# A change to a kernel

A Trainium2 kernel in raw Bass. Each change is traced through the code before it is run; then its result is given, and at the end why.

## The inputs

From the reference program:

~~~python
kernel_name = 'mk_hybrid_d1_jaxref_r8_9e6b59'
~~~

The reference program's inputs, by name, type and shape:

~~~text
L0_attn_a_x: float32 [8, 256, 256]
L0_attn_a_w_qkv: float32 [256, 768]
L0_attn_a_w_out: float32 [256, 256]
L0_attn_a_q_gain: float32 [16]
L0_attn_b_key: float32 [2, 256, 256]
L0_attn_b_value: float32 [2, 256, 256]
L0_attn_b_Wqkv: float32 [768, 256]
L0_attn_b_Wproj: float32 [256, 256]
L0_attn_b_bproj: float32 [256]
L0_ffn_router_w: float32 [256, 64]
L0_ffn_router_bias: float32 [64]
L0_ffn_wg: float32 [64, 256, 64]
L0_ffn_wu: float32 [64, 256, 64]
L0_ffn_wd: float32 [64, 64, 256]
L0_ffn_swg: float32 [2, 256, 256]
L0_ffn_swu: float32 [2, 256, 256]
L0_ffn_swd: float32 [2, 256, 256]
~~~

## The kernel

This version passes the check below. Parts that the changes do not touch are left out, as marked.

~~~python
from contextlib import ExitStack
import numpy as np
import concourse.bass as bass
from concourse import mybir
F32 = mybir.dt.float32
BF16 = mybir.dt.bfloat16
I32 = mybir.dt.int32
U32 = mybir.dt.uint32
ALU = mybir.AluOpType
ACT = mybir.ActivationFunctionType
AX = mybir.AxisListType
P = 128
B, S, D = 8, 256, 256
NT = B * S // P
TB = S // P
GT = 4
GROUPS = NT // GT
KC = D // P
H, HD = 16, 16
VW = 32
E, FF, K = 64, 64, 4
SH = 512
SC = SH // P
TERMS = [(0, 0), (0, 1), (1, 0), (1, 1), (0, 2), (2, 0)]
KR = len(TERMS) * HD
KM = KR + 24
NTILE = B * S * K // P + E
SLOTS = NTILE * P
EPS_LN, EPS_UNIT = 1e-5, 1e-6
GRING = 2 * TB * K
PAIRS = NTILE // 2
FIXED = PAIRS // 2
RING, XRING, YRING, FRING, GROUP = 4, 8, 4, 20, 4
# ... lines 34 to 39 stand in the diff
    def __call__(self, run, count):
        value = count + run * self.per_run
        return self.sem, (max(value, 0) if isinstance(value, int) else value)
def pipeline(eng, items, depth, unroll, step):
    first = 2 * depth
    loops = (items - first) // unroll
    flags = lambda s: [0 <= s - d < items for d in range(depth + 1)]
    for s in range(first):
        step(s, s % unroll, flags(s))
    with eng.Fori(0, loops) as i:
        for j in range(unroll):
            step(i * unroll + (first + j), (first + j) % unroll, [True] * (depth + 1))
    for s in range(first + loops * unroll, items + depth):
        step(s, s % unroll, flags(s))
def build(nc, t):
    with ExitStack() as ctx:
        def sb(name, shape, dt=F32):
            return ctx.enter_context(nc.sbuf_tensor(name, shape, dt))
        def signal(name, per_run=0):
            return Signal(ctx.enter_context(nc.semaphore(name)), per_run)
        X = sb("X", [P, NT, D])
        stats = sb("stats", [P, NT, 6])
        mv = sb("mv", [P, NT, 2])
        ve = sb("ve", [P, NT])
        rstd = sb("rstd", [P, NT])
        bstats = sb("bstats", [P, TB, 6])
        bmv = sb("bmv", [P, TB, 2])
        bve = sb("bve", [P, TB])
        brstd = sb("brstd", [P, TB])
        bsd = sb("bsd", [P, TB])
        bshift = sb("bshift", [P, TB])
        mhalf = sb("mhalf", [P, NT])
        xn = sb("xn", [P, TB, D])
        xt = sb("xt", [P, KC, S])
        ident = sb("ident", [P, P])
        cb = sb("cb", [P, 5 * P], BF16)
        identb, mask_s, mask_t, ltri, onesb = (cb[:, i * P:(i + 1) * P] for i in range(5))
        hot = sb("hot", [P, H])
        mparts = sb("mparts", [P, 2, TB, 24], BF16)
        negmax = sb("negmax", [P, 2, S], BF16)
        rotm = sb("rotm", [P, P])
        headsum = sb("headsum", [P, 32])
        tables = sb("tables", [P, 1024])
        headsel = tables[:, 0:512].rearrange("p (c n) -> p c n", c=2 * KC)
        cs = tables[:, 512:1024].rearrange("p (a n) -> p a n", a=2)
        gain = sb("gain", [P, KC])
        weights = [sb(f"weights{r}", [P, 2048]) for r in range(2)]
        wqk = [w[:, 0:1024].rearrange("p (c n) -> p c n", c=KC) for w in weights]
        wv = [w[:, 1024:1536].rearrange("p (c n) -> p c n", c=KC) for w in weights]
        wo = [w[:, 1536:2048].rearrange("p (c n) -> p c n", c=KC) for w in weights]
        bproj = sb("bproj", [P, D])
        rw = sb("rw", [P, KC, E])
        rb = sb("rb", [P, E])
        iot = sb("iot", [P, E])
# ... lines 94 to 103 left out
        v_all = big[:, 0:NT * D].rearrange("p (i h d) -> p i h d", i=NT, h=H)
# ... lines 105 to 108 left out
        qs = [arena[:, 4096 * i:4096 * i + 2048].bitcast(BF16).rearrange("p (h n) -> p h n", h=H) for i in range(3)]
        ks = [arena[:, 4096 * i + 2048:4096 * i + 4096].bitcast(BF16).rearrange("p (h n) -> p h n", h=H) for i in range(3)]
# ... lines 111 to 130 left out
        vb = [tmp[:, 4096 + 1024 * i:5120 + 1024 * i].rearrange("p (t h w) -> p t h w", t=TB, h=H) for i in range(3)]
# ... lines 132 to 135 left out
        mx = tmp[:, 8704:8736].rearrange("p (t h) -> p t h", h=H)
# ... lines 137 to 179 left out
        ps = [ctx.enter_context(nc.psum_tensor(f"ps{i}", [P, 512], F32)) for i in range(8)]
# ... lines 181 to 196 left out
        s1_done, mx_ready, mT_done = signal("s1_done", 128), signal("mx_ready", 128), signal("mT_done", 16)
# ... lines 198 to 211 left out
        slot_ready, tef_ready, teT_done, te_ready = signal("slot_ready", 4), signal("tef_ready", 1), signal("teT_done", 1), signal("te_ready", 1)
        zeroed, scattered = signal("zeroed"), signal("scattered", 16 * NT * K)
        gu_done, sth_ready, sga_ready, sg_ready = signal("gu_done", 16), signal("sth_ready", 16), signal("sga_ready", 16), signal("sg_ready", 16)
        sd_done, sx_added = signal("sd_done", 8), signal("sx_added", 8)
        fixed_in = [signal(f"fixed_in{i}", 80 * len(range(i, FGROUPS, FSLOTS))) for i in range(FSLOTS)]
        over_in = [signal(f"over_in{i}", 64 * FIXED // RING) for i in range(RING)]
        xd_in = [signal(f"xd_in{i}", 16 * PAIRS // XRING) for i in range(XRING)]
        y_out = [signal(f"y_out{i}", 16 * PAIRS // YRING) for i in range(YRING)]
        eT_done, ext_ready, egu_done, eth_ready = (signal(n, PAIRS) for n in ("eT_done", "ext_ready", "egu_done", "eth_ready"))
        eg_ready, eh_ready, ed_done, ya_ready, yv_ready = (signal(n, PAIRS) for n in ("eg_ready", "eh_ready", "ed_done", "ya_ready", "yv_ready"))
        y_zeroed = signal("y_zeroed")
        g_in = [signal(f"g_in{i}", 16 * NT * K // GRING) for i in range(GRING)]
        g_used = signal("g_used", NT * K)
        bstat_done, baggr_done = signal("bstat_done"), signal("baggr_done")
        bve_ready, bsd_ready, brstd_ready, stored = signal("bve_ready"), signal("bsd_ready"), signal("brstd_ready"), signal("stored")
        FIRST = ("ident", "wqk0", "wv0")
        SECOND = ("gain", "headsum", "headsel", "rotm", "cs")
        CONSTS = [(cload, "cload"), (ident[:, :], "ident"), (rotm[:, :], "rotm"), (headsum[:, :], "headsum"), (headsel, "headsel"),
                  (cs, "cs"), (gain[:, :], "gain"), (bproj[:, :], "bproj"), (rw[:, :, :], "rw"),
                  (rb[:, :], "rb"), (iot[:, :], "iot"), (jcol[:, :], "jcol"), (swg[:, :, :], "swg"),
                  (swu[:, :, :], "swu"), (swd[:, :, :], "swd")]
        for r in range(2):
            CONSTS += [(wqk[r], f"wqk{r}"), (wv[r], f"wv{r}"), (wo[r], f"wo{r}")]
        LATER = 16 * (len(CONSTS) - len(FIRST) - len(SECOND) - 1)
        x_tiles = t["x"].rearrange("b (t p) d -> p (b t) d", p=P)
        out_tiles = t["out"].rearrange("b (t p) d -> p (b t) d", p=P)
        parts = t["parts"]
        xd, yd = t["xd"], t["yd"]
        epsu = sb("epsu", [P, 1])[:, :]
        bias_added, stat_a = signal("bias_added"), signal("stat_a", 2 * B)
        yT1_done, yt1_ready, op1_done, x1_added = (signal(n) for n in ("yT1_done", "yt1_ready", "op1_done", "x1_added"))
        stat_b, settled = signal("stat_b"), signal("settled")
        pairk_ready, msum_ready = signal("pairk_ready", GROUPS), signal("msum_ready", GROUPS)
        cum0, cum_half, disp = signal("cum0"), signal("cum_half", GROUPS), signal("disp")
        disp_base = [0]
        block = ctx.enter_context(nc.Block())
        barriers = {}
        def barrier(e, name):
            barriers[name] = barriers.get(name, 0) + 1
            e.drain().then_inc(phase_end.sem, 1)
            e.wait_ge(phase_end.sem, 3 * barriers[name])
        def down_bank(j, half):
            return ps[4 + j % 2 * 2 + half]
        def over_pair(m):
            return m // 2 + m % 2 * (FIXED // 2)
        def rows_of(table, s):
            first_row = (s // 2 if s % 2 == 0 else FIXED + over_pair(s // 2)) * 2 * P
            return table[first_row:first_row + 2 * P, :].rearrange("(t p) d -> p t d", p=P)
        def load_fixed(e, g):
            i, e0 = g % FSLOTS, 2 * GROUP * g
            gu = gu_slot[i].rearrange("p (e n) -> p e n", e=2 * GROUP)
            dn = down_slot[i].rearrange("p (m a n) -> p m a n", m=GROUP, a=2)
            e.dma_start(gu, t["we"][e0:e0 + 2 * GROUP, :, 0:4 * FF].rearrange("e p n -> p e n")).then_inc(fixed_in[i].sem, 16)
            down = t["we"][e0:e0 + 2 * GROUP, :, 4 * FF:].rearrange("(m t) (a f) n -> t a f m n", t=2, a=2)
# ... lines 266 to 272 stand in the diff
        def turn_bank(r, b):
            return ps[7] if b >= TB else ps[b if r == 0 else 2 + b]
        def rank_bank(r, g):
            return ps[6] if g else ps[1 if r == 0 else 4]
        @block.sync
        def _(sp):
            source = {name: dst for dst, name in CONSTS}
            def load_x(q):
                sp.dma_start(X[:, q * NT // 4:(q + 1) * NT // 4, :], x_tiles[:, q * NT // 4:(q + 1) * NT // 4, :]).then_inc(x_in[q].sem, 16)
            load_x(0)
            for name in FIRST:
                sp.dma_start(source[name], t[name]).then_inc(consts_in.sem, 16)
            load_x(1)
            for name in SECOND:
                sp.dma_start(source[name], t[name]).then_inc(heads_in.sem, 16)
            load_x(2)
            load_x(3)
            sp.dma_start(cload, t["cload"][:, 2048:]).then_inc(cload_in.sem, 16)
            for dst, name in CONSTS:
                if name not in FIRST + SECOND + ("cload",):
                    sp.dma_start(dst, t[name]).then_inc(later_in.sem, 16)
            def clear_tiles(b):
                n = NTILE // B
                sp.dma_start(xd.rearrange("(p a) d -> p a d", a=NTILE)[:, bass.ds(b * n, n), :],
                             zero[:, :].rearrange("p (a d) -> p a d", a=1).broadcast_to([P, n, D])).then_inc(zeroed.sem, 16)
            sp.wait_ge(setup_done.sem, 2)
            for r in range(2):
                def store_parts(b):
                    sp.wait_ge(*p3_ready(r, b + 1))
                    dst = parts[b].rearrange("s q n -> (s q) n").rearrange("(d k h) n -> h d k n", d=HD, h=8)
                    for h8 in range(8):
                        sp.dma_start(dst[h8], pt[b % 2][HD * h8:HD * h8 + HD].rearrange("p s (c n) -> p (s c) n", c=4)
                                     ).then_inc(parts_stored[b % 2].sem, 16)
                def load_stack(b):
                    for side, dst in ((0, qs[b % 3]), (1, ks[b % 3])):
                        for n, term in enumerate(TERMS):
                            src = parts[b].rearrange("s q n -> (s q) n").rearrange("(d k h) n -> k d h n", d=HD, h=H)[term[side] * 2 + side]
                            sp.dma_start(dst[HD * n:HD * n + HD, :, :], src).then_inc(stack_in[b % 3].sem, 16)
                sp.wait_ge(*hot_ready(r, 1))
                for i in range(1, 3):
                    sp.dma_start(ks[i][KR:KM, :, :], ks[0][KR:KM, :, :]).then_inc(hot_ready.sem, 16)
                for b in range(B):
                    store_parts(b)
                    if b == 2:
                        sp.wait_ge(cast_done.sem, 1)
                    if b in (2, 4):
                        sp.wait_ge(*parts_stored[b // 2 - 1](r, 128))
                        load_stack(b // 2 - 1)
                for i in range(2):
                    sp.wait_ge(*parts_stored[i](r, 128 * B // 2))
                for b in range(2, B):
                    if b >= 3:
                        sp.wait_ge(*s2_done(r, (b - 2) * H))
                    load_stack(b)
# ... lines 327 to 339 left out
                sp.wait_ge(*s2_done(r, B * H))
# ... lines 341 to 362 left out
        def _(pool):
            pool.memset(mhalf[:, :], -0.5).then_inc(vpad.sem, 1)
            pool.wait_ge(vpad.sem, 1)
            for r in range(2):
                def mark_heads(i):
                    pool.tensor_copy(ks[i][KR:KM, :, :], hot[KR:KM, :].rearrange("p (h o) -> p h o", o=1).broadcast_to([KM - KR, H, S])
# ... lines 369 to 448 left out
                        pv = pool.value_load(te[0:1, over_pair(s // 2):over_pair(s // 2) + 1], min_val=0, max_val=EMPTY)
                        pool.dma_start(xpair[i], rows_of(xd, s), cond=(pv & 127) < E).then_inc(xd_in[i].sem, 16)
                def store_over(s):
                    pv = pool.value_load(te[0:1, over_pair(s // 2):over_pair(s // 2) + 1], min_val=0, max_val=EMPTY)
                    pool.wait_ge(*ya_ready(r, s + 1))
                    pool.wait_ge(*yv_ready(r, s + 1))
                    pool.dma_start(rows_of(yd, s), ypair[s % YRING], cond=(pv & 127) < E).then_inc(y_out[s % YRING].sem, 16)
                pool.wait_ge(*te_ready(r, 1))
                pool.wait_ge(*scattered(r, 16 * NT * K))
                pool.wait_ge(y_zeroed.sem, 16 * B)
                for s in range(XRING):
                    load_rows(s)
                for s in range(PAIRS):
                    if s + XRING < PAIRS:
                        pool.wait_ge(*eT_done(r, s + 1))
                        load_rows(s + XRING)
                    if s >= 3 and s % 2 == 0:
                        store_over(s - 3)
                store_over(PAIRS - 3)
                store_over(PAIRS - 1)
                for i in range(YRING):
                    pool.wait_ge(*y_out[i](r, 16 * PAIRS // YRING))
                for b in range(B):
                    for m in range(TB * K):
                        n = b * TB * K + m
                        if n >= GRING:
                            pool.wait_ge(*g_used(r, n - GRING + 1))
                        pool.indirect_dma_start(gring[n % GRING], None, yd[:, :],
                                                bass.IndirectOffsetOnAxis(ap=slot[:, b * TB + m % TB, m // TB:m // TB + 1], axis=0)
                                                ).then_inc(g_in[n % GRING].sem, 16)
        @block.tensor
        def _(pe):
            pe.wait_ge(consts_in.sem, 16 * len(FIRST))
            def late_in(run, b, half):
                pe.wait_ge(*sg_ready(run, 2 * b + half))
                for w, bank in ((swg, ps[4]), (swu, ps[5])):
                    for j in range(2):
                        ch = half * 2 + j
                        for c in range(KC):
                            mm = pe.matmul(bank[:, j * S:(j + 1) * S], w[:, c, ch * P:(ch + 1) * P],
                                           xnt_all[:, c, b * S:b * S + S], start=(c == 0), stop=(c == KC - 1))
                mm.then_inc(gu_done.sem, 1)
            def late_out(run, b):
                pe.wait_ge(*sg_ready(run, 2 * b + 2))
                pe.wait_ge(*sx_added(run, b))
                for tt in range(TB):
                    for ch in range(SC):
                        mm = pe.matmul(ps[6][:, tt * D:(tt + 1) * D], late_g[(b - EARLY) % 2][:, ch, tt * P:(tt + 1) * P],
                                       swd[:, ch, :], start=(ch == 0), stop=(ch == SC - 1))
                mm.then_inc(sd_done.sem, 1)
            for r in range(2):
                if r == 1:
                    barrier(pe, "pe")
                def scores(b, h):
# ... lines 503 to 510 stand in the diff
                        mm = pe.matmul(bank[:, at:at + keys], qs[i][0:KR, h, tt * P:(tt + 1) * P],
                                       ks[i][0:KR, h, 0:keys], start=True, stop=True)
                    mm.then_inc(s1_done.sem, 1)
                def project_step(s, i, has):
                    if has[0]:
                        pe.wait_ge(*xn_ready(r, s * 2 + 2))
                        pe.wait_ge(*xt_ready(r, s))
                        for tt in range(TB):
                            for c in range(KC):
                                mm = pe.transpose(ps[0][:, c * S + tt * P:c * S + tt * P + P],
                                                  xn[:, tt, c * P:(c + 1) * P], ident[:, :])
                        mm.then_inc(xT_done.sem, 1)
                    if has[1] and r == 0:
                        if isinstance(s, int) and s == 1:
                            pe.wait_ge(heads_in.sem, 16 * len(SECOND))
                        pe.wait_ge(sq_ready.sem, s)
                        pe.wait_ge(nrm_ready.sem, s - 1)
                        for c in range(2 * KC):
                            mm = pe.matmul(ps[4][32 * c:32 * c + 32, 0:S], headsum[:, :], sq[:, c * S:(c + 1) * S],
                                           start=True, stop=True)
                        mm.then_inc(ss_done.sem, 1)
                    if has[0]:
                        pe.wait_ge(*xt_ready(r, s + 1))
                        for side in range(2):
                            pe.wait_ge(*qk_raw(r, s * 2))
                            for j in range(2):
                                col = side * D + j * P
                                for c in range(KC):
                                    mm = pe.matmul(ps[1 + side][:, j * S:(j + 1) * S], wqk[r][:, c, col:col + P],
                                                   xt[:, c, :], start=(c == 0), stop=(c == KC - 1))
                            mm.then_inc(qk_done.sem, 1)
                    if has[1] and r == 0:
                        pe.wait_ge(rinv_ready.sem, s)
                        pe.wait_ge(qn_ready.sem, (s - 1) * 3)
                        for c in range(2 * KC):
                            mm = pe.matmul(ps[5 + c // 2 * 2][:, c % 2 * S:c % 2 * S + S], headsel[:, c, :], rinv,
                                           start=True, stop=True)
                        mm.then_inc(spread_done.sem, 1)
                        if isinstance(s, int) and s == B:
                            pe.wait_ge(cast_done.sem, 1)
                            pe.wait_ge(later_in.sem, LATER)
                            pe.wait_ge(*qk_raw(r, 2 * B))
                            scores(0, 0)
                            scores(0, 1)
                    if has[0]:
                        pe.wait_ge(*v_out(r, s))
                        for tt in range(TB):
                            for c in range(KC):
                                mm = pe.matmul(ps[3][:, tt * D:(tt + 1) * D], xt[:, c, tt * P:(tt + 1) * P],
                                               wv[r][:, c, :], start=(c == 0), stop=(c == KC - 1))
                        mm.then_inc(v_done.sem, 1)
                    if has[1] and r == 0:
                        pe.wait_ge(qn_ready.sem, s * 3)
                        pe.wait_ge(rope_ready.sem, (s - 1) * 2)
                        for side in range(2):
                            mm = pe.matmul(ps[6][:, side * S:(side + 1) * S], rotm[:, :],
                                           qf[1 - i][:, side * 512:side * 512 + S], start=True, stop=True)
                        mm.then_inc(rot_done.sem, 1)
                if r == 0:
                    pipeline(pe, B, 2, 2, project_step)
                    pe.wait_ge(rope_ready.sem, 2 * B)
                    pe.wait_ge(nrm_ready.sem, B)
                else:
                    late_in(0, EARLY, 0)
                    late_in(0, EARLY, 1)
                    late_out(0, EARLY)
                    for b in range(B):
                        if b in (2, 3):
# ... lines 579 to 587 stand in the diff
                        pe.wait_ge(*neg_spread(r, b * 2 + h // 8 + 1))
                    if h == 0 and b < 3:
                        pe.wait_ge(*hot_ready(r, 1 if b == 0 else 33))
                    if b == 0 and h == 0:
                        pe.wait_ge(*v_out(r, B))
                    pe.wait_ge(*exp_ready(r, b * H + h - 1))
                    bank = ps[2 + h % 2]
                    for kb in range(TB):
                        q0 = kb * P if causal(r) else 0
                        mm = pe.matmul(bank[:, kb * S:kb * S + S - q0], ks[i][0:KM, h, kb * P:(kb + 1) * P],
                                       qs[i][0:KM, h, q0:S], start=True, stop=not causal(r))
                        if causal(r):
                            mm = pe.matmul(bank[:, kb * S:kb * S + P], identb, mask_t, start=False, stop=True)
                    mm.then_inc(s2_done.sem, 1)
                def weigh(b, g, kb):
                    if kb == 0:
                        if g == 0:
                            pe.wait_ge(*vb_ready(r, b + 1))
                        pe.wait_ge(*exp_ready(r, b * H + 4 * g + 4))
                        pe.wait_ge(*ot_ready(r, b * 4 + g - 1))
                    q0 = kb * P if causal(r) else 0
                    for j in range(4):
                        h = 4 * g + j
                        mm = pe.matmul(ps[4][32 * j:32 * j + VW, g % 2 * S + q0:g % 2 * S + S], vb[b % 3][:, kb, h, :],
                                       prob[h % 8][:, kb * S:kb * S + S - q0], start=(kb == 0), stop=(kb == TB - 1))
                    if kb == TB - 1:
                        mm.then_inc(pv_done.sem, 1)
                def turn_group(b, g):
                    pe.wait_ge(*ot_ready(r, b * 4 + g + 1))
                    pe.wait_ge(*y_ready(r, b * 4 + g))
                    if r == 0 and g == 0:
                        pe.wait_ge(yt_ready.sem, b)
                    for tt in range(TB):
                        mm = pe.transpose(ps[6][:, tt * P:(tt + 1) * P], ot[g % 2][:, tt * P:(tt + 1) * P], ident[:, :])
                    mm.then_inc(oT_done.sem, 1)
                def turn_output(b):
                    pe.wait_ge(*y_ready(r, b * 4 + 4))
                    for tt in range(TB):
                        for c in range(KC):
                            mm = pe.transpose(ps[6][:, c * S + tt * P:c * S + tt * P + P],
                                              yrow[:, tt * D + c * P:tt * D + (c + 1) * P], ident[:, :])
                    mm.then_inc(yT_done.sem, 1)
                def output(b):
                    pe.wait_ge(yt_ready.sem, b + 1)
                    pe.wait_ge(*neg_out(r, min(2 * b + 4, 2 * B)))
                    for tt in range(TB):
                        for c in range(KC):
                            mm = pe.matmul(ps[7][:, tt * D:(tt + 1) * D], yt[:, c * S + tt * P:c * S + tt * P + P],
                                           wo[r][:, c, :], start=(c == 0), stop=(c == KC - 1))
                    mm.then_inc(op_done.sem, 1)
                def turn_maxima(b, q):
                    pe.wait_ge(*lo_ready(r, b * 2 + q + 1))
                    pe.wait_ge(*neg_out(r, b * 2 + q))
                    if r == 0 and q == 0:
# ... lines 642 to 678 left out
                for s in range(B + 2):
                    first, second, third = s < B, 1 <= s <= B, s >= 2
                    for h in range(H + 1):
                        if first and h < H and s * H + h >= early_scores:
                            scores(s, h)
                        if second and h < H:
# ... lines 685 to 701 left out
                        if s == B and h == 0 and r == 0:
                            pe.wait_ge(*mx_ready(r, B * H))
# ... lines 704 to 736 left out
                def shared_in(s, half):
# ... lines 738 to 741 left out
                    for w, bank in ((swg, ps[half]), (swu, ps[2 + half])):
                        for j in range(2):
                            ch = half * 2 + j
                            for c in range(KC):
                                mm = pe.matmul(bank[:, j * S:(j + 1) * S], w[:, c, ch * P:(ch + 1) * P],
                                               xnt_all[:, c, s * S:s * S + S], start=(c == 0), stop=(c == KC - 1))
                    mm.then_inc(gu_done.sem, 1)
                def shared_out(s):
                    pe.wait_ge(*sg_ready(r, s * 2 + 2))
                    pe.wait_ge(*sx_added(r, s))
# ... lines 752 to 825 left out
        def _(act):
# ... lines 827 to 837 left out
            for r in range(2):
# ... lines 839 to 872 left out
                def mark_heads(i):
                    copy(ks[i][KR:KM, :, :], hot[KR:KM, :].rearrange("p (h o) -> p h o", o=1).broadcast_to([KM - KR, H, S])
# ... lines 875 to 931 left out
                def exponent(b, h):
                    act.wait_ge(*s2_done(r, b * H + h + 1))
# ... lines 934 to 940 left out
                for s in range(B + 2):
                    first, second, third = s < B, 1 <= s <= B, s >= 2
                    for h in range(H):
# ... lines 944 to 1021 left out
        def _(dve):
# ... lines 1023 to 1051 left out
                for m in terms:
                    k, tt = m // TB, m % TB
                    dve.wait_ge(*g_in[i * TB * K + m](run, 16 * (b // 2 + 1) if isinstance(b, int) else (b - i + 2) * 8))
                    if k:
                        dve.wait_ge(*g_used(run, b * TB * K + (m - 1)))
                        settle()
                    at = bass.ds(b * TB + tt, 1)
                    xr = X[:, at, :].rearrange("p a d -> p (a d)")
                    dve.scalar_tensor_tensor(out=xr, in0=gring[i * TB * K + m], scalar=comb[:, at, k:k + 1].rearrange("p a o -> p (a o)"),
                                             in1=xr, op0=ALU.mult, op1=ALU.add).then_inc(g_used.sem, 1)
            def batch_norm(b):
                dve.wait_ge(*g_used(0, (b + 1) * TB * K))
                settle()
                for tt in range(TB):
                    dve.bn_stats(bstats[:, tt, :], X[:, bass.ds(b * TB + tt, 1), :].rearrange("p a d -> p (a d)")).then_inc(bstat_done.sem, 1)
                dve.wait_ge(bstat_done.sem, (b + 1) * TB)
                settle()
                for tt in range(TB):
                    dve.bn_aggr(bmv[:, tt, :], bstats[:, tt, :]).then_inc(baggr_done.sem, 1)
                dve.wait_ge(baggr_done.sem, (b + 1) * TB)
                settle()
                dve.wait_ge(bsd_ready.sem, b)
                dve.tensor_scalar(bve[:, :], bmv[:, :, 1], EPS_LN, None, ALU.add).then_inc(bve_ready.sem, 1)
            def batch_scale(b):
                dve.wait_ge(bsd_ready.sem, b + 1)
                dve.wait_ge(*xn_ready(1, b * TB))
                dve.reciprocal(brstd[:, :], bsd[:, :]).then_inc(brstd_ready.sem, 1)
                dve.wait_ge(brstd_ready.sem, 2 * b + 1)
                settle()
                dve.scalar_tensor_tensor(out=bshift[:, :], in0=bmv[:, :, 0], scalar=-1.0, in1=brstd[:, :],
                                         op0=ALU.mult, op1=ALU.mult).then_inc(brstd_ready.sem, 1)
            def split_rest(b):
                dve.wait_ge(*p1_ready(1, b + 1))
                dve.wait_ge(*p2_ready(1, b))
                dve.wait_ge(*p3_ready(1, b))
                dve.tensor_tensor(res, qr[b % 2], pt[b % 2][:, 0, :], ALU.subtract).then_inc(res_ready.sem, 1)
            def split_last(b):
                dve.wait_ge(*p2_ready(1, b + 1))
                dve.tensor_tensor(pt[b % 2][:, 2, :], res, pt[b % 2][:, 1, :], ALU.subtract).then_inc(p3_ready.sem, 1)
            def late_gate(run, b, half):
                dve.wait_ge(*sth_ready(run, 2 * b + half + 1))
                dve.scalar_tensor_tensor(out=late_th[half], in0=late_th[half], scalar=1.0, in1=ps[4][:, :],
                                         op0=ALU.add, op1=ALU.mult).then_inc(sga_ready.sem, 1)
                dve.wait_ge(*sga_ready(run, 2 * b + half + 1))
                settle()
                dve.scalar_tensor_tensor(out=late_g[(b - EARLY) % 2][:, 2 * half:2 * half + 2, :].rearrange("p c n -> p (c n)"),
                                         in0=late_th[half], scalar=0.5, in1=ps[5][:, :],
                                         op0=ALU.mult, op1=ALU.mult).then_inc(sg_ready.sem, 1)
            def late_add(run, b):
                dve.wait_ge(*sd_done(run, b + 1))
                xb = X[:, b * TB:b * TB + TB, :]
                dve.tensor_tensor(xb, xb, ps[6][:, :].rearrange("p (t d) -> p t d", t=TB), ALU.add).then_inc(sx_added.sem, 1)
                dve.wait_ge(*sx_added(run, b + 1))
            for r in range(2):
# ... lines 1106 to 1112 stand in the diff
                        for tt in range(TB):
                            ins = dve.tensor_tensor_reduce(masked[:, h % 2, tt * P:tt * P + tt * P + P], bank[:, tt * P:tt * P + tt * P + P],
                                                           hide[:, P - tt * P:2 * P], -1.0, 3.0e38, ALU.add, ALU.min, mx[:, tt, h:h + 1])
                    else:
                        ins = dve.tensor_reduce(mx[:, 0:TB, h], bank[:, :].rearrange("p (t n) -> p t n", t=TB), AX.X, ALU.max, negate=True)
                    ins.then_inc(mx_ready.sem, 1)
                def project_step(s, i, has):
                    if has[0]:
                        dve.wait_ge(*xT_done(r, s))
                        if isinstance(s, int) and s in (0, 2):
                            dve.wait_ge(*rstd_ready(r, s // 2 + 1))
                        normalise(s, xn_ready)
                    if isinstance(s, int) and s == 0:
                        quarter_stats(1)
                    if isinstance(s, int) and s == 1:
                        quarter_stats(2)
                        quarter_stats(3)
                    if isinstance(s, int) and s == 3:
                        dve.wait_ge(cast_done.sem, 1)
                        dve.memset(hide[:, 0:P], 0.0).then_inc(hide_ready.sem, 1)
                        dve.tensor_copy(hide[:, P:2 * P], mask_s).then_inc(hide_ready.sem, 1)
                        dve.wait_ge(hide_ready.sem, 2)
                    if has[2]:
                        roped = qf[i].rearrange("p (a n) -> p a n", a=2)[:, :, 0:S]
                        cos = cs[:, 0:1, :].broadcast_to([P, 2, S])
                        sin = cs[:, 1:2, :].broadcast_to([P, 2, S])
                        rt2 = rt.rearrange("p (a n) -> p a n", a=2)
                        dve.wait_ge(rot_done.sem, s - 1)
                        dve.tensor_tensor(rt2, ps[6][:, :].rearrange("p (a n) -> p a n", a=2), sin, ALU.mult).then_inc(rope_ready.sem, 1)
                        dve.tensor_tensor(roped, roped, cos, ALU.mult).then_inc(rope_ready.sem, 1)
                        dve.wait_ge(rope_ready.sem, (s - 1) * 2)
                        dve.tensor_tensor(roped, roped, rt2, ALU.add).then_inc(qf_ready.sem, 1)
                        if isinstance(s, int) and s == B + 1:
                            maximum(0, 2)
                            maximum(0, 3)
                    if has[1]:
                        dve.wait_ge(nrm_ready.sem, s)
                        dve.wait_ge(spread_done.sem, s - 1)
                        dve.reciprocal(rinv, nrm).then_inc(rinv_ready.sem, 1)
                    if has[2]:
                        n = s - 2
                        src, part = qf[i], pt[i]
                        dve.wait_ge(*p1_ready(r, n + 1))
                        dve.wait_ge(*p2_ready(r, n))
                        dve.wait_ge(*p3_ready(r, n))
                        dve.tensor_tensor(res, src, part[:, 0, :], ALU.subtract).then_inc(res_ready.sem, 1)
                        if isinstance(s, int) and s == B + 1:
                            maximum(0, 4)
                        dve.wait_ge(*p2_ready(r, n + 1))
                        dve.tensor_tensor(part[:, 2, :], res, part[:, 1, :], ALU.subtract).then_inc(p3_ready.sem, 1)
                    if has[1]:
                        raw, q = qr[1 - i], qf[1 - i]
                        dve.wait_ge(spread_done.sem, s)
                        for c in range(KC):
                            dve.scalar_tensor_tensor(out=q[:, c * S:(c + 1) * S], in0=raw[:, c * S:(c + 1) * S],
                                                     scalar=gain[:, c:c + 1], in1=ps[5][:, c * S:(c + 1) * S],
                                                     op0=ALU.mult, op1=ALU.mult).then_inc(qn_ready.sem, 1)
                        dve.tensor_tensor(q[:, 512:1024], raw[:, 512:1024], ps[7][:, :], ALU.mult).then_inc(qn_ready.sem, 1)
                    if isinstance(s, int) and s == 3:
                        dve.wait_ge(*rstd_ready(r, 4))
                    if isinstance(s, int) and s == B:
                        maximum(0, 0)
                        maximum(0, 1)
                if r == 0:
                    pipeline(dve, B, 2, 2, project_step)
                else:
                    late_gate(0, EARLY, 0)
                    for b in range(B):
                        combine(0, b, b % 2, range(0, 6))
                        if b >= 2:
                            split_rest(b - 2)
                        if b == 0:
                            late_gate(0, EARLY, 1)
                        if b == 1:
                            late_add(0, EARLY)
                        if b in (3, 4):
                            late_gate(0, EARLY + 1, b - 3)
                        if b == 5:
                            late_add(0, EARLY + 1)
                        combine(0, b, b % 2, range(6, TB * K))
                        batch_norm(b)
# ... lines 1194 to 1208 stand in the diff
                    dve.wait_ge(*oT_done(r, b * 4 + g + 1))
                    o4 = ps[6][:, 0:2 * P].rearrange("p (t j w) -> p t j w", t=TB, j=4)
                    rs3 = rs.rearrange("p (t j o) -> p t j o", t=TB, o=1)
                    dve.reciprocal(rs3, o4[:, :, :, HD:HD + 1]).then_inc(rs_ready.sem, 1)
                    dve.wait_ge(*rs_ready(r, b * 4 + g + 1))
                    if r == 0:
                        y4 = yrow.rearrange("p (t g j d) -> p t g j d", t=TB, g=4, j=4)[:, :, g, :, :]
                    else:
                        y4 = y_all.rearrange("p (b t) d -> p t b d", t=TB)[
                            :, :, (4 * g) % B:(4 * g) % B + 4, b * (2 * HD) + HD * (g // 2):b * (2 * HD) + HD * (g // 2) + HD]
                    dve.tensor_tensor(y4, o4[:, :, :, 0:HD], rs3.broadcast_to([P, TB, 4, HD]), ALU.mult).then_inc(y_ready.sem, 1)
                def split_maxima(b, q):
                    n = b * 2 + q
                    m = mx[:, 0:TB, 8 * q:8 * q + 8]
                    left = rem.rearrange("p (t h) -> p t h", t=TB)
                    hi, mid, lo = (mparts[:, q, :, 8 * k:8 * k + 8] for k in range(3))
                    dve.wait_ge(*mx_ready(r, b * H + 8 * q + 8))
                    dve.wait_ge(*mT_done(r, n - 1))
                    dve.tensor_copy(hi, m).then_inc(hi_ready.sem, 1)
                    dve.wait_ge(*hi_ready(r, n + 1))
                    dve.tensor_tensor(left, m, hi, ALU.subtract).then_inc(rem_ready.sem, 1)
                    dve.wait_ge(*rem_ready(r, n + 1))
                    dve.tensor_copy(mid, left).then_inc(mid_ready.sem, 1)
                    dve.wait_ge(*mid_ready(r, n + 1))
                    dve.tensor_tensor(lo, left, mid, ALU.subtract).then_inc(lo_ready.sem, 1)
                def add_out(s, added, out):
                    b = s - 1
                    xb = X[:, bass.ds(b * TB, TB), :]
                    dve.tensor_tensor(xb, xb, out[:, :].rearrange("p (t d) -> p t d", t=TB), ALU.add).then_inc(added.sem, 1)
                    dve.wait_ge(added.sem, s)
                    settle()
                    for tt in range(TB):
                        dve.bn_stats(stats[:, bass.ds(b * TB + tt, 1), :].rearrange("p a o -> p (a o)"),
                                     X[:, bass.ds(b * TB + tt, 1), :].rearrange("p a d -> p (a d)")).then_inc(stat_a.sem, 1)
                    variance(r, b)
                def clear_ranks():
                    dve.memset(cum[0], 0.0).then_inc(cum0.sem, 1)
                    dve.memset(one64, 1.0).then_inc(cum0.sem, 1)
                    dve.memset(limit, float(P)).then_inc(cum0.sem, 1)
                    dve.memset(tiles[1], 0.0).then_inc(cum0.sem, 1)
                    dve.tensor_scalar(old_at, iot[:, :], float(P), None, ALU.mult).then_inc(cum0.sem, 1)
                    dve.wait_ge(cum0.sem, 5 * r + 5)
                    if r == 0:
                        dve.tensor_copy(iotb[:, :], iot[:, :]).then_inc(topk.sem, 1)
                def pick(g):
                    c0 = 1 + 11 * (g + r * GROUPS)
                    lg = ps[5][:, 0:GT * E].rearrange("p (t e) -> p t e", t=GT)
                    ohg = oh[:, g * GT:g * GT + GT, :, :]
                    m = msk[g % 2].rearrange("p (t e) -> p t e", t=GT)
                    dve.wait_ge(*lg_done(r, g + 1))
                    dve.tensor_tensor(lb.rearrange("p (t e) -> p t e", t=GT), lg,
                                      rb[:, :].rearrange("p (a e) -> p a e", a=1).broadcast_to([P, GT, E]), ALU.add).then_inc(topk.sem, 1)
                    dve.wait_ge(*ex_ready(r, g - 1))
                    dve.tensor_reduce(nmx[g % 2], lg, AX.X, ALU.max, negate=True).then_inc(nmx_ready.sem, 1)
# ... lines 1263 to 1327 left out
                for s in range(B + 2):
                    first, second, third = s < B, 1 <= s <= B, s >= 2
                    for h in range(H):
                        if first:
                            if s * H + h >= early_maxima:
                                maximum(s, h)
# ... lines 1334 to 1403 left out
                def add_shared(s):
# ... lines 1405 to 1407 left out
                    dve.tensor_tensor(xb, xb, ps[4][:, :].rearrange("p (t d) -> p t d", t=TB), ALU.add).then_inc(sx_added.sem, 1)
# ... lines 1409 to 1436 left out
                def gated(j):
                    bank = ps[2 + j % 2]
                    dve.wait_ge(*eth_ready(r, j + 1))
                    dve.scalar_tensor_tensor(out=eg[j % 2], in0=eth[j % 2], scalar=1.0, in1=bank[:, 0:P],
# ... lines 1441 to 1443 left out
                    dve.scalar_tensor_tensor(out=eh[j % 4], in0=eg[j % 2], scalar=0.5, in1=bank[:, P:2 * P],
# ... lines 1445 to 1471 left out
EVEN_FIRST = list(range(0, H, 2)) + list(range(1, H, 2))
def constants():
    eye = np.eye(P, dtype=np.float32)
    cload = np.zeros((P, 2048 + 5 * P), np.float32)
    sel = cload[:, 0:2048].reshape(P, H, P)
    for part in range(3):
        for h in range(H):
# ... lines 1479 to 1499 left out
def layout(v):
# ... lines 1501 to 1503 left out
    w = g["L0_attn_a_w_qkv"].reshape(D, 3, H, HD)[:, :, EVEN_FIRST, :].reshape(D, 3 * D)
    a["wqk0"], a["wv0"] = chunked(w[:, :2 * D]), chunked(w[:, 2 * D:])
    a["wo0"] = chunked(g["L0_attn_a_w_out"].reshape(H, HD, D)[EVEN_FIRST].reshape(D, D))
    a["gain"] = np.repeat(g["L0_attn_a_q_gain"][EVEN_FIRST], HD).reshape(KC, P).T
    w = g["L0_attn_b_Wqkv"].reshape(H, 3, HD, D).transpose(3, 1, 0, 2).reshape(D, 3 * D)
# ... lines 1509 to 1532 left out
~~~

## The check

Each version is built for the chip and then run in the instruction-level simulator with its race detector on. The run must end, and the outputs must be finite and agree with the reference within bounds. A version can fail by a data race, a semaphore race, a deadlock, NaN or inf, wrong values, a read of memory that it has not written, or a refusal by the build. The simulator fills memory that was never written with NaN and refuses most reads of bytes that still belong to an earlier tile.

## Change 1, to the kernel above

~~~diff
--- before.py
+++ after.py
@@ -34,6 +34,7 @@
 FSLOTS, FGROUPS = FRING // GROUP, FIXED // GROUP
 EMPTY = E + 128 * E
 EARLY = 6
+AHEAD = 8
 class Signal:
     def __init__(self, sem, per_run):
         self.sem, self.per_run = sem, per_run
@@ -266,7 +267,9 @@
             for half in range(2):
                 for a in range(2):
                     e.dma_start(dn[FF * half:FF * half + FF, :, a, :], down[half, a]).then_inc(fixed_in[i].sem, 16)
-        def score_bank(n):
+        def score_bank(r, n):
+            if r == 1 and n < AHEAD:
+                return ps[4 + n % 4]
             return ps[(0, 1, 5)[n % 3]]
         def causal(r):
             return r == 0
@@ -503,8 +506,8 @@
                     i, n = b % 3, b * H + h
                     if h == 0:
                         pe.wait_ge(*stack_in[i](r, 16 * len(TERMS) * 2 * (b // 3 + 1)))
-                    pe.wait_ge(*mx_ready(r, n - 2))
-                    bank = score_bank(n)
+                    pe.wait_ge(*mx_ready(r, n - 3 if r == 1 and n < AHEAD else n - 2))
+                    bank = score_bank(r, n)
                     for tt in range(TB):
                         keys = (tt + 1) * P if causal(r) else S
                         at = tt * P if causal(r) else tt * S
@@ -579,9 +582,14 @@
                             late_in(0, EARLY + 1, b - 2)
                         if b == 4:
                             late_out(0, EARLY + 1)
+                        if b == 6:
+                            pe.wait_ge(*sx_added(0, B))
+                        if b >= 6:
+                            for h in range(4 * b - 24, 4 * b - 20):
+                                scores(0, h)
                         project_step(b, b % 2, (True, False))
                     pe.wait_ge(*qk_raw(r, 2 * B))
-                early_scores = 2 if r == 0 else 0
+                early_scores = 2 if r == 0 else AHEAD
                 def probs(b, h):
                     i = b % 3
                     if h % 8 == 0:
@@ -1106,7 +1114,7 @@
                 if r == 1:
                     barrier(dve, "dve")
                 def maximum(b, h):
-                    bank = score_bank(b * H + h)
+                    bank = score_bank(r, b * H + h)
                     dve.wait_ge(*s1_done(r, b * H + h + 1))
                     if causal(r):
                         dve.wait_ge(*mx_ready(r, b * H + h - 1))
@@ -1194,15 +1202,19 @@
                         batch_scale(b)
                         if b >= 2:
                             split_last(b - 2)
+                        if b == 6:
+                            for h in range(4):
+                                maximum(0, h)
+                    maximum(0, 4)
+                    maximum(0, 5)
                     split_rest(B - 2)
-                    maximum(0, 0)
-                    maximum(0, 1)
+                    maximum(0, 6)
                     split_last(B - 2)
+                    maximum(0, 7)
                     split_rest(B - 1)
-                    maximum(0, 2)
-                    maximum(0, 3)
+                    maximum(0, 8)
                     split_last(B - 1)
-                early_maxima = 5 if r == 0 else 4
+                early_maxima = 5 if r == 0 else 9
                 def group(b, g):
                     if g == 0 and r == 0:
                         dve.wait_ge(yT_done.sem, b)
~~~

### Trace

1. Hunks in order.
 - `AHEAD = 8`, a constant.
 - `score_bank(r, n)`: in run 1, n = 0..7 use ps[4 + n % 4]; otherwise still ps 0, 1, 5.
 - `scores`: waits `mx_ready(r, n - 3)` for run 1 and n < 8, else n - 2; passes r.
 - Tensor queue, run 1 projection loop: at b = 6 waits `sx_added(0, B)`; at b = 6, 7 issues scores(0, 0..3) and (0, 4..7) ahead of `project_step`. `early_scores` becomes 8.
 - `maximum` passes r.
 - Vector queue, run 1: maxima 0..3 at the end of b = 6, then 4 and 5, split_rest(6), 6, split_last(6), 7, split_rest(7), 8, split_last(7). `early_maxima` becomes 9.

2. Indices. At b = 6 `range(4 * b - 24, 4 * b - 20)` is 0..3; at b = 7 it is 4..7. The main loop skips n < 8 and begins with scores(0, 8). The Vector order is 0..3, 4, 5, 6, 7, 8, then the loop from 9. Each n appears once per engine and ascending, so a count n + 1 on `s1_done` or `mx_ready` names the same head on both sides. Run 0 keeps its formula, banks and 2/5 early counts.

3. Do the counts work in run 1? `signal("mx_ready", 128)` makes `mx_ready(1, -3)` equal 125, already met after run 0. For n = 3 it is 128, also met. For n = 4 it is 129: maximum 0 done, and n = 4 reuses ps4 from n = 0. For n = 7 it is 132: maximum 3 done, and ps7 was n = 3. The depth of four banks matches n - 3 exactly.

4. The seam at n = 8. Its bank is (0, 1, 5)[2] = ps5, last used by n = 5, read by maximum 5. The wait is `mx_ready(1, 6)`, maxima 0..5 complete. That closes with no slack. n = 9 takes ps0, which projection used for transposes; the last `project_step(7)` waits `xt_ready(r, 8)` before its q/k matmuls. n = 10 takes ps1, covered by `pe.wait_ge(*qk_raw(r, 2 * B))`. n = 11 takes ps5 again and waits for nine maxima, which include head 8.

5. Are ps4..7 free at b = 6? The Trainium skill (PSUM page) says two engines touching one bank and quadrant together is a collision, even on different columns, so every reader matters. `late_in` writes ps4 and ps5, `late_out` writes ps6. For b = EARLY + 1 = 7, `late_in` runs at loop b = 2, 3 and `late_out` at b = 4. The readers are late_gate (ps4, ps5) and late_add (ps6); the last late_add is `late_add(0, EARLY + 1)` at Vector b = 5, whose increment is the eighth of run 0. `pe.wait_ge(*sx_added(0, B))` waits for 8. It follows both gates through `sg_ready` and `sd_done`. The activation that feeds `sth_ready` precedes the gate too. The run 1 branch of `project_step` touches only ps0..3, since its other parts require `r == 0`.

6. ps7 is not touched by `late_in` or `late_out`. Its run 0 users include `down_bank`, which spans ps4..7. `barrier(pe, "pe")` drains the queue and waits for `phase_end` from three parties, before anything of run 1; `dve` takes part visibly. The activation side's call stands in the omitted lines, but a count of 3 needs a third party. No printed line uses ps7 between that barrier and score 3.

7. Operands. scores(0, h) reads `qs[0][0:KR]` and `ks[0][0:KR]`, guarded by `stack_in[0](1, 192)`. Can that count be reached while the Tensor queue stands at b = 6? The sync queue issues load_stack(0) after store_parts(2), which needs `p3_ready(1, 3)`. That is split_last(2), run by the Vector queue at the end of b = 4. So no increment depends on project_step(6). `hot_ready(r, 1)` precedes the store loop; its run 1 producer is in omitted lines. The early reads do not touch rows KR to KM, so the marker copy cannot race with them.

8. Does load_stack overwrite qs[0] later? Index 0 returns at b = 3, behind `s2_done(r, (b - 2) * H)`, i.e. after all second passes of b = 0. scores(1, h) uses index 1. The early reads come earlier than before, so the overwrite is further off.

9. Deadlock at b = 6 and 7. The Tensor queue at b = 6 needs late_add from Vector b = 5, whose inputs are late_out at Tensor b = 4, gathers, and split_rest(3), none of which needs project_step(6). It proceeds. At b = 7, score 4 needs maximum 0, which the Vector queue reaches after batch_scale(6) and split_last(4). Could those need project_step(7)? batch_scale(6) waits for the normalisation of batch 5 and for bsd(6). split_last(4) needs p2 of batch 4. Step 7's xn needs batch_scale(7), which the Vector queue issues after split_last(4), so p2 of batch 4 cannot depend on step 7. The maxima 0..3 need scores from b = 6 only. No cycle.

10. After the loop: maxima 4 and 5 need scores issued before project_step(7). Scores 6 and 7 wait for three and four maxima, met at b = 6. So maxima 6 and 7 pass, with split_rest(6) and split_last(6) between them as before.

11. maximum(0, 8) precedes split_last(7). Score 8 lies behind project_step(7) and `qk_raw(r, 16)`. Could those wait for p3 of batch 7? Two raw buffers `qr[b % 2]` mean batch 7 reuses the one read by split_rest(5), issued at Vector b = 7. p2 of batch 7 needs split_rest(7), issued before maximum 8. Neither needs split_last(7).

12. Could a Tensor instruction at s = 0, h < 8 wait for the Vector loop? turn_maxima(0, 0) waits `lo_ready(r, 1)`, produced by split_maxima after maximum 8 has been passed. If it stood before scores(0, 8), the queues would cross. In the printed body scores(s, h) comes first in each h trip; the placement of turn_maxima is in omitted lines. split_maxima needs eight maxima, so a turn at h = 8 or later follows score 8. This stays open only on the unseen placement.

13. Later users of ps4, 6, 7. The maxima turn waits for `lo_ready`, and split_maxima waits `mx_ready(r, 8)`, so heads 0..7 have all been read. `weigh` into ps4 waits for `exp_ready(4)`, behind s2 and `neg_spread`. `turn_group` follows those. No early score bank is overwritten unread.

14. The SBUF side of the earlier maxima: run 1 takes the tensor_reduce branch, which writes only `mx` (tmp 8704..8735) and not `masked`. At b = 6 the gather ring is still live for batch 7; its address is in omitted lines. Visible neighbours, vb (tmp 4096..7167), do not reach 8704. mx columns 0..8 are read next by split_maxima in run 1; run 0's reads are behind the barrier. The tensor_reduce input is PSUM, single source, on the Vector engine, which is allowed.

15. Weighing: bank reuse closes by exact counts, the handover of ps4..6 by `sx_added(0, B)`, ps7 by the barrier, and the queues show no cycle. The riskiest access is score 8 into ps5, closed by `mx_ready(r, n - 2)` = 6. Remaining doubt is the unseen aliasing of mx and the unseen place of turn_maxima. The forecast is a pass.

Verdict before the run: it passes the check (chance of passing: 86 in 100).

### Result

The version passed the check.

## Why change 1 passed

A near version failed with a data race:

~~~text
PsumBankConflict: PSUM bank conflict (core 0): PE WRITE(ps4) and the earlier DVE READ(ps4) both use PSUM bank 4, partitions 0-31, and nothing orders them: the earlier instruction is DVE instruction #1388 and engine PE is only synchronized with DVE instructions through #1386.
Prior Instruction I-20919 : DVE TensorReduce wait:S[s1_done]>=129 out=[dt.float32@tmp_set+8704:[[8800, 128], [16, 2]]] in=[dt.float32@ps4_set:[[512, 128], [256, 2], [1, 256]]] op=AluOpType.max axis=AxisListType.X negate=True  update:S[mx_ready]++1
[cut]
~~~

From that version to this one:

~~~diff
--- before.py
+++ after.py
@@ -507,5 +507,5 @@
                     if h == 0:
                         pe.wait_ge(*stack_in[i](r, 16 * len(TERMS) * 2 * (b // 3 + 1)))
-                    pe.wait_ge(*mx_ready(r, n - 4 if r == 1 and n < AHEAD else n - 2))
+                    pe.wait_ge(*mx_ready(r, n - 3 if r == 1 and n < AHEAD else n - 2))
                     bank = score_bank(r, n)
                     for tt in range(TB):
~~~

The easiest place to break is the second use of each early score bank. In run 1 `return ps[4 + n % 4]` gives heads 0 and 4 the same ps4, so score 4 may write only after maximum 0 has read. `signal("mx_ready", 128)` makes `mx_ready(r, n - 3 ...)` equal 129 for n = 4, which is exactly maximum 0 done. Heads 5, 6 and 7 wait for 130, 131 and 132 in the same way.

The near version's `n - 4` gave 128 for n = 4, a count already reached at the end of run 0, so the wait ordered nothing. Its message names this pair from the Vector side: a TensorReduce with `wait:S[s1_done]>=129`, which is head 0 of run 1, reading ps4, against a PE write to ps4. The writer is likely score 4, which the Tensor queue issues at b = 7 ahead of `project_step(7)`. The message says PE was synchronised only through #1386, short of #1388.

The rule comes from the message and the PSUM page: two engines on one bank and quadrant need an order. The handover of ps4, ps5 and ps6 from run 0 rests on `pe.wait_ge(*sx_added(0, B))`, that of ps7 on the barrier. At the far seam, head 8 returns to ps5, last used by head 5, and `n - 2` = 6 covers maximum 5.

The trace in hindsight. The forecast was right. Step 3 decided it: n = 4 waits for 129, the very count the near version lacked; step 4 closed the seam at head 8. Step 15 ranks head 8 as riskiest, while the run that failed shows head 0 on ps4, with head 4 the likely writer.

Step 10 is false in "with split_rest(6) and split_last(6) between them": `split_rest(B - 2)` stands before `maximum(0, 6)`, so only split_last(6) lies between maxima 6 and 7. Its conclusion stands.

Steps 6, 7, 12 and 14 touched left-out lines: the third barrier party, the marker's producer, the place of turn_maxima, and aliasing of mx. The pass settles these for the simulator: no hang and no reported race. It settles nothing about the chip.

To carry over. When a change gives early work its own ring of banks, check that the reuse wait at ring depth names the previous reader of the same bank, with the per-run offset included, and recheck the seam back to the old ring.
